# A change to a kernel

A Trainium2 kernel in raw Bass. Each change is traced through the code before it is run; then its result is given, and at the end why.

## The inputs

From the reference program:

~~~python
kernel_name = 'mk_vit_tower_d1_tok_img1024_r4_202159'
~~~

The reference program's inputs, by name, type and shape:

~~~text
x: float32 [64, 3, 96, 96]
L0_tok_ln1_g: float32 [768]
L0_tok_ln1_b: float32 [768]
L0_tok_W_proj: float32 [768, 256]
L0_tok_b_proj: float32 [256]
L0_tok_ln2_g: float32 [256]
L0_tok_ln2_b: float32 [256]
L0_tok_cls_token: float32 [1, 1, 256]
L0_tok_pos_emb: float32 [1, 37, 256]
L0_attn_Wq: float32 [256, 256]
L0_attn_bq: float32 [256]
L0_attn_Wk: float32 [256, 256]
L0_attn_bk: float32 [256]
L0_attn_Wv: float32 [256, 256]
L0_attn_bv: float32 [256]
L0_ffn_router_w: float32 [256, 8]
L0_ffn_router_b: float32 [8]
L0_ffn_w1: float32 [8, 256, 1024]
L0_ffn_b1: float32 [8, 1024]
L0_ffn_w2: float32 [8, 1024, 256]
L0_ffn_b2: float32 [8, 256]
L0_ffn_ln_g: float32 [256]
L0_ffn_ln_b: float32 [256]
~~~

## The kernel

This version passes the check below. Parts that the changes do not touch are left out, as marked.

~~~python
from contextlib import ExitStack
import concourse.bass as bass
from concourse import mybir
fp32 = mybir.dt.float32
fp32r = mybir.dt.float32r
bf16 = mybir.dt.bfloat16
i32 = mybir.dt.int32
u32 = mybir.dt.uint32
u16 = mybir.dt.uint16
ALU = mybir.AluOpType
ACT = mybir.ActivationFunctionType
AX = mybir.AxisListType
EPS = 1e-5
MASKED = -3.0e38
def rep(ap, dim, n):
    shape = list(ap.shape)
    shape[dim] = n
    return ap.broadcast_to(shape)
def vit_tower(nc, x, ln1_g, ln1_b, w_proj, b_proj, ln2_g, ln2_b, cls_token, pos_emb,
              wq_t, bq, wk_t, bk, wv_t, bv, router_w, router_b, w1, b1, w2, b2, ln_g, ln_b, out):
    IMAGES, PATCHES, PD = x.shape
    ED = w_proj.shape[1]
    L = PATCHES + 1
    PER = 128 // L
    P = 112
    TILES = -(-IMAGES // PER)
    LIVE_LAST = (IMAGES - PER * (TILES - 1)) * L
    PC = PD // 128
    EC = ED // 128
    E, _, HID = w1.shape
    HC = HID // 128
    CAP = int(IMAGES * L * 1.5 / E)
    JT = -(-CAP // P)
    SLOTS = JT * P
    COLS = E * JT
    PAD = 24
    Q = 2 * TILES
    HALF = PD // 2
    TRASH = Q * P
    WAYS = 16
    SHIFTS = [12, 8, 4, 0]
    ctx = ExitStack()
    with ctx:
        def sb(name, shape, dt=fp32):
            return ctx.enter_context(nc.sbuf_tensor(name, shape, dt))
        def sem(name):
            return ctx.enter_context(nc.semaphore(name))
        x2_rows = nc.dram_tensor("x2_rows", [TILES * P, ED], fp32, kind="Internal").ap()
        y_rows = nc.dram_tensor("y_rows", [TRASH + COLS * P, ED], fp32, kind="Internal").ap()
# ... lines 50 to 89 left out
        ZT = 14
        FILLS = -(-Q // ZT)
        zero = scratch
        GATES = PAD * P
# ... lines 94 to 96 left out
        def tiles(first, n):
            return scratch[:, first * ED:(first + n) * ED].rearrange("p (a f) -> p a f", f=ED)
# ... lines 99 to 123 left out
        H = sb("H", [P, TILES, ED])
        LG = sb("LG", [P, E, TILES])
# ... lines 126 to 137 left out
        V = sb("V", [P, E, PAD])
# ... lines 139 to 161 left out
        ok = sb("ok", [P, E, TILES])
        base1 = sb("base1", [P, E, TILES])
        aslot = sb("aslot", [P, E, TILES])
        s12 = sb("s12", [P, 2, TILES])
        hi = sb("hi", [P, Q])
        lo = sb("lo", [P, Q])
        wtok = sb("wtok", [P, 2, TILES])
        iorow = sb("iorow", [P, P])
        qidx = sb("qidx", [P, Q])
        row1 = sb("row1", [P, 1])
        iorowb = sb("iorowb", [P, P], bf16)
        ohval = sb("ohval", [P, Q, 2, COLS], bf16)
        trash = sb("trash", [P, COLS])
        drow = sb("drow", [P, COLS])
        empty = sb("empty", [P, COLS])
        kch = sb("kch", [P, COLS])
        idf = sb("idf", [P, COLS])
        gidx = sb("gidx", [P, COLS], u32)
        didx = sb("didx", [P, COLS], u32)
        WS = EC * HID
        halves = sb("halves", [128, 4 * WS + 2 * HC * SLOTS], fp32r)
        w1h, w1l = (halves[:, k * WS:(k + 1) * WS].rearrange("p (c h) -> p c h", c=EC) for k in range(2))
        w2h, w2l = (halves[:, k * WS:(k + 1) * WS].rearrange("p (k o) -> p k o", k=HC) for k in range(2, 4))
        hh, hl = (halves[:, 4 * WS + k * HC * SLOTS:4 * WS + (k + 1) * HC * SLOTS]
                  .rearrange("p (k s) -> p k s", k=HC) for k in range(2))
        highh = wproj.rearrange("p c e -> p (c e)")[:, 0:GATES // 2].bitcast(u16)
        xnTh, xnTl = (halves[:, k * PC * P:(k + 1) * PC * P] for k in range(2))
        assert 2 * PC * P <= WS
        wph, wpl = (halves[:, 4 * WS + k * PC * ED:4 * WS + (k + 1) * PC * ED]
                    .rearrange("p (c e) -> p c e", c=PC) for k in range(2))
        gst = sb("gst", [P, 2, JT], u32)
        dst = sb("dst", [P, 2, JT], u32)
        xgh = sb("xgh", [128, EC, SLOTS], fp32r)
        xgl = sb("xgl", [128, EC, SLOTS], fp32r)
        hr = wproj.rearrange("p c e -> p (c e)")[:, 0:2 * SLOTS].rearrange("p (s r) -> p s r", s=2)
        yin = halves[0:P, 0:Q * ED].bitcast(fp32).rearrange("p (q f) -> p q f", q=Q)
        ystat = sb("ystat", [P, 2, 6])
        ymv = sb("ymv", [P, 2, 2])
        yrs = sb("yrs", [P, 2, 2])
        pz = ctx.enter_context(nc.psum_tensor("pz", [128, 2, 512], fp32))
        pall = ctx.enter_context(nc.psum_tensor("pall", [128, 6, 512], fp32))
        def bank(b):
            return pz[:, b, :] if b < 2 else pall[:, b - 2, :]
        def pall_half(a, b, which):
            return pall[:, a:b, 0:4 * P].bitcast(u16).rearrange("p b (r h) -> p b r h", h=2)[:, :, :, which]
        c_w = sem("c_w"); c_g = sem("c_g"); c_a = sem("c_a"); c_l = sem("c_l"); c_pool = sem("c_pool"); c_dve = sem("c_dve"); c_pe = sem("c_pe")
        s_zero = sem("s_zero"); s_xz = sem("s_xz"); s_fill = sem("s_fill")
        x_in = [sem("x_in0"), sem("x_in1")]
        x_st = sem("x_st"); x_mv = sem("x_mv"); x_rs0 = sem("x_rs0"); x_rs = sem("x_rs"); x_nb = sem("x_nb"); x_n = sem("x_n")
        xT_ps = sem("xT_ps"); xT_sb = sem("xT_sb"); z_ps = sem("z_ps"); xT_lo = sem("xT_lo"); wp_hi = sem("wp_hi"); c_zb = sem("c_zb")
        z_st = sem("z_st"); z_mv = sem("z_mv"); z_rs0 = sem("z_rs0"); z_rs = sem("z_rs"); z_n = sem("z_n")
        h_g = sem("h_g"); h_ok = sem("h_ok")
        h_st = sem("h_st"); h_mv = sem("h_mv"); h_rs0 = sem("h_rs0"); h_rs = sem("h_rs"); x1_ok = sem("x1_ok")
        x1T_ps = sem("x1T_ps"); x1T_sb = sem("x1T_sb"); qk_ps = sem("qk_ps"); v_ps = sem("v_ps")
        qk_sb = sem("qk_sb"); v_sb = sem("v_sb"); s_ps = sem("s_ps"); s_msk = sem("s_msk"); s_nmx = sem("s_nmx")
        p_ok = sem("p_ok"); pT_ps = sem("pT_ps"); pT_sb = sem("pT_sb"); o_ps = sem("o_ps")
        r_inv = sem("r_inv"); g_h = sem("g_h"); g_st = sem("g_st"); g_mv = sem("g_mv")
        g_rs0 = sem("g_rs0"); g_rs = sem("g_rs"); x2_ok = sem("x2_ok")
        x2_out = [sem("x2_out0"), sem("x2_out1")]
        x2T_ps = sem("x2T_ps"); x2T_sb = sem("x2T_sb"); l_ps = sem("l_ps"); l_sb = sem("l_sb")
        d_seq = sem("d_seq")
        r_dl = sem("r_dl"); r_ed = sem("r_ed"); r_V = sem("r_V"); r_VT = sem("r_VT"); r_high = sem("r_high"); r_won = sem("r_won")
        r_n = sem("r_n"); r_pick = sem("r_pick"); r_thr = sem("r_thr"); r_ge = sem("r_ge"); r_pos = sem("r_pos")
        r_lo = sem("r_lo"); r_hi = sem("r_hi"); r_val = sem("r_val"); r_list = sem("r_list"); r_idx = sem("r_idx")
        w1_in = sem("w1_in"); w2_in = sem("w2_in")
        w1_hi = sem("w1_hi"); w1_lo = sem("w1_lo"); w2_hi = sem("w2_hi"); w2_lo = sem("w2_lo")
        i_st = sem("i_st")
        i_dst = sem("i_dst")
        g_in = [[sem(f"g_in{a}_{b}") for b in range(JT)] for a in range(2)]
        gT_ps = sem("gT_ps"); x_hi = sem("x_hi"); x_lo = sem("x_lo"); h_hi = sem("h_hi"); h_lo = sem("h_lo"); u_ps = sem("u_ps"); u_sb = sem("u_sb")
        y_ps = sem("y_ps"); y_free = sem("y_free"); y_sb = sem("y_sb");
        y_out = [sem("y_out0"), sem("y_out1")]
        hb = sem("hb")
        z_in = [sem("z_in0"), sem("z_in1")]
        a_ok = sem("a_ok"); c_ok = sem("c_ok"); c_st = sem("c_st"); c_mv = sem("c_mv"); c_rs0 = sem("c_rs0")
        c_rs = sem("c_rs"); c_d = sem("c_d"); u_ok = sem("u_ok"); o_ok = sem("o_ok")
        o_out = [sem("o_out0"), sem("o_out1")]
        block = ctx.enter_context(nc.Block())
        def live(t):
            return not isinstance(t, int) or 0 <= t < TILES
        def need(eng, s, n):
            if not isinstance(n, int) or n > 0:
                eng.wait_ge(s, n)
        turn = {}
        def plain(eng, *waits):
            for w, n in waits:
                need(eng, w, n)
            if not isinstance(waits[0][1], int):
                if eng.engine not in turn:
                    turn[eng.engine] = sem(f"turn_{len(turn)}")
                eng.sem_inc(turn[eng.engine], 1)
        N_W, N_G, N_A, N_L = 16 * 4, 16 * 4 * PER, 16 * 8, 16 * 4
        SKEW = 5
        STEPS = TILES + SKEW
        def pipeline(eng, step, lo_, hi_, first=0):
            assert (hi_ - lo_) % 2 == 0
            for i in range(first, lo_):
                step(i, i % 2)
            with eng.Fori(0, (hi_ - lo_) // 2) as j:
                i = j * 2 + lo_
                step(i, lo_ % 2)
                step(i + 1, (lo_ + 1) % 2)
            for i in range(hi_, STEPS):
                step(i, i % 2)
        def at(t):
            return t if isinstance(t, int) else bass.ds(t, 1)
        def tile_of(buf, t):
            if isinstance(t, int):
                return buf[:, t, :]
            return buf[:, bass.ds(t, 1), :].rearrange("p a f -> p (a f)")
        def col(buf, t):
            return buf[:, t:t + 1] if isinstance(t, int) else buf[:, bass.ds(t, 1)]
        def ycount(q, par):
            return 16 * (q // 2 + 1) if isinstance(q, int) else (q - par + 2) * 8
        def e_count(e, par, n):
            return (e // 2 + 1) * n if isinstance(e, int) else (e - par + 2) * (n // 2)
        @block.sync
        def _(sp):
            def load_x(t, par):
                n = min(PER, IMAGES - PER * t) if isinstance(t, int) else PER
                for m in range(PER):
                    if m < n:
                        src = x[PER * t + m] if isinstance(t, int) else \
                            x[bass.ds(t * PER + m, 1)].rearrange("a r f -> (a r) f")
                        sp.dma_start(xin[m * L + 1:(m + 1) * L, par, :], src).then_inc(x_in[par], 16)
            yz = y_rows[0:TRASH, :].rearrange("(p q) f -> p q f", q=Q)
            x2_v = x2_rows.rearrange("(p t) f -> p t f", t=TILES)
            sp.wait_ge(s_xz, 1)
            load_x(0, 0)
            def load(done, dst_, src):
                sp.dma_start(dst_, src).then_inc(done, 16)
            sp.wait_ge(s_zero, 1)
            for m in range(PER):
                load(c_g, g2m[m * L + 1:(m + 1) * L, :], rep(ln2_g, 0, PATCHES))
                load(c_g, posadd[m * L + 1:(m + 1) * L, :], rep(ln2_b, 0, PATCHES))
                load(c_g, posadd[m * L:m * L + 1, :], cls_token)
                load(c_g, posb[m * L:(m + 1) * L, :], pos_emb)
            load_x(1, 1)
            def step(i, par):
                t = i + 2
                if live(t):
                    need(sp, x_n, i + 1)
                    load_x(t, par)
                t = i - 4
                if live(t):
                    need(sp, x2_ok, t + 1)
                    dram = x2_v[:, at(t), :]
                    if isinstance(t, int):
                        dram = x2_v[:, t:t + 1, :]
                    sp.dma_start(dram, x2[:, par:par + 1, :]).then_inc(x2_out[par], 16)
                if isinstance(i, int) and i == 1:
                    load(c_l, lng[:, :], rep(ln_g, 0, P))
                    load(c_l, lnb[:, :], rep(ln_b, 0, P))
                    load(c_l, b1t[:, :], b1)
                    load(c_l, b2b[:, :, :].rearrange("p a b -> p (a b)"), rep(b2, 0, P))
                if isinstance(i, int) and 0 <= i - 2 < FILLS:
                    if i == 2:
                        sp.wait_ge(s_xz, 2)
                    a, b = (i - 2) * ZT, min((i - 1) * ZT, Q)
                    sp.dma_start(yz[:, a:b, :], zero[:, 0:(b - a) * ED].rearrange("p (q f) -> p q f", f=ED))\
                        .then_inc(s_fill, 16)
            pipeline(sp, step, 7, 19)
            def load_w1(e):
                src = w1[e:e + 1] if isinstance(e, int) else w1[bass.ds(e, 1)]
                sp.dma_start(w1r[:, :, :], src.rearrange("a (c p) h -> p (a c) h", p=128)).then_inc(w1_in, 16)
            def load_w2(e):
                src = w2[e:e + 1] if isinstance(e, int) else w2[bass.ds(e, 1)]
                sp.dma_start(w2r[:, :, :], src.rearrange("a (k p) o -> p (a k) o", p=128)).then_inc(w2_in, 16)
            sp.wait_ge(x_n, TILES)
            sp.wait_ge(xT_ps, TILES)
            sp.wait_ge(z_ps, TILES)
            load_w1(0)
            load_w2(0)
            sp.wait_ge(g_in[0][JT - 1], 16)
            with sp.Fori(0, E - 1) as j:
                sp.wait_ge(w1_lo, j + 1)
                load_w1(j + 1)
                sp.wait_ge(w2_lo, j * 2 + 2)
                load_w2(j + 1)
            for par in range(2):
                sp.wait_ge(y_out[par], 16 * JT * E // 2)
            y_v = y_rows[0:TRASH, :].rearrange("(p q) f -> p q f", q=Q)
            PAIRS = TILES // 2
            o_v = out[0:(TILES - 1) * PER * L, :].rearrange("(t r) f -> r t f", r=PER * L)
            def load_y(q, par):
                cols = slice(4 * q, 4 * q + 4) if isinstance(q, int) else bass.ds(q * 4, 4)
                sp.dma_start(yin[:, cols, :], y_v[:, cols, :]).then_inc(z_in[par], 16)
            def store(q, par):
                sp.wait_ge(o_ok, q * 2 + 2)
                src = yo[:, 2 * par:2 * par + 2, :]
                dst_ = o_v[:, 2 * q:2 * q + 2, :] if isinstance(q, int) else o_v[:, bass.ds(q * 2, 2), :]
                sp.dma_start(dst_[0:96, :, :], src[0:96, :, :]).then_inc(o_out[par], 16)
                sp.dma_start(dst_[96:PER * L, :, :], src[96:PER * L, :, :]).then_inc(o_out[par], 16)
            for q in range(4):
                if q >= 2:
                    sp.wait_ge(z_in[q % 2], ycount(q - 2, q % 2))
                load_y(q, q % 2)
            with sp.Fori(0, (PAIRS - 5) // 2) as j:
                for par in range(2):
                    q = j * 2 + par
                    sp.wait_ge(z_in[par], ycount(q + 2, par))
                    load_y(q + 4, par)
                    store(q, par)
            q = PAIRS - 5
            sp.wait_ge(z_in[0], ycount(q + 2, 0))
            load_y(q + 4, 0)
            for q in range(q, PAIRS - 1):
                store(q, q % 2)
            t = TILES - 2
            sp.wait_ge(o_ok, TILES)
            rows_ = PER * L
            for a, b, k in ((0, 96, 0), (96, rows_, 0), (0, 32, 1), (32, LIVE_LAST, 1)):
                sp.dma_start(out[(t + k) * rows_ + a:(t + k) * rows_ + b, :], yo[a:b, k, :]).then_inc(o_out[0], 16)
            sp.wait_ge(o_out[0], 32 * (PAIRS // 2) + 64)
            sp.wait_ge(o_out[1], 32 * (PAIRS // 2))
            for par in range(2):
                sp.wait_ge(x2_out[par], 16 * (TILES // 2))
                sp.wait_ge(y_out[par], 16 * JT * E // 2)
        @block.scalar
        def _(act):
            def load(done, dst_, src):
                nc.scalar.dma_start(dst_, src).then_inc(done, 16)
            load(c_w, wproj[:, :, :], w_proj.rearrange("(c p) e -> p c e", p=128))
            load(c_w, ln1g[:, :], ln1_g)
            load(c_w, ln1b[:, :], ln1_b)
            load(c_w, bproj[:, :], b_proj)
            act.wait_ge(c_pool, 1)
            nc.scalar.copy(ones2[:, :], onesrow[:, 0:P])
            def norm_x(t, par):
                need(act, x_nb, t + 1)
                need(act, xT_ps, t - 1)
                nc.scalar.activation(xn[:, par, :], xin[:, par, :], ACT.Identity, bias=rs[:, 0, 2:3],
                                     scale=rs[:, 0, 1:2]).then_inc(x_n, 1)
            act.wait_ge(c_w, N_W)
            for c in range(PC):
                a = nc.scalar.activation(wph[:, c, :], wproj[:, c, :], ACT.Copy, scale=ln1g[:, c:c + 1])
            a.then_inc(wp_hi, 1)
            load(c_a, wq[:, :, :], wq_t.rearrange("(c p) o -> p c o", p=128))
            load(c_a, wk[:, :, :], wk_t.rearrange("(c p) o -> p c o", p=128))
            load(c_a, wv[:, :, :], wv_t.rearrange("(c p) o -> p c o", p=128))
            load(c_a, bqk[:, 0:EC], bq)
            load(c_a, bqk[:, EC:2 * EC], bk)
            load(c_a, bvb[:, :], rep(bv, 0, P))
            load(c_a, rw[:, :, :], router_w.rearrange("(c p) e -> p c e", p=128))
            load(c_a, rbb[:, :], rep(router_b, 0, P))
            norm_x(0, 0)
            def step(i, par):
                t = i - 3
                if live(t):
                    need(act, s_nmx, t + 1)
                    need(act, pT_ps, t)
                    need(act, r_inv, t - 1)
                    nc.scalar.activation(prob[:, :], masked[:, :], ACT.Exp, bias=nmax[:, 0:1], scale=1.0 / ED,
                                         accum_out=psumr[:, (par + 1) % 2:(par + 1) % 2 + 1]).then_inc(p_ok, 1)
                t = i
                if live(t):
                    need(act, xT_ps, t + 1)
                    need(act, z_ps, t)
                    nc.scalar.copy(xnTh.rearrange("p (b r) -> p b r", b=2), pz[:, :, 0:3 * P]).then_inc(xT_sb, 1)
                if isinstance(i, int) and i == 2:
                    act.wait_ge(c_a, N_A)
                t = i - 2
                if live(t):
                    need(act, qk_ps, t + 1)
                    need(act, s_ps, t)
                    for c in range(2 * EC):
                        a = nc.scalar.activation(qkT[:, c, :], bank(3)[:, c * P:(c + 1) * P], ACT.Identity,
                                                 bias=bqk[:, c:c + 1])
                    a.then_inc(qk_sb, 1)
                t = i - 3
                if live(t):
                    need(act, pT_ps, t + 1)
                    need(act, o_ps, t)
                    nc.scalar.copy(probT[:, :], bank(5)[0:P, 0:P]).then_inc(pT_sb, 1)
                t = i + 1
                if live(t):
                    norm_x(t, (par + 1) % 2)
                t = i - 1
                if live(t):
                    need(act, x1T_ps, t + 1)
                    need(act, v_ps, t - 1)
                    nc.scalar.copy(x1T[:, (par + 1) % 2, :], bank(6)[:, 0:EC * P]).then_inc(x1T_sb, 1)
                t = i - 4
                if live(t):
                    need(act, x2T_ps, t + 1)
                    need(act, l_ps, t)
                    nc.scalar.copy(x2T[:, :], bank(4)[:, 0:EC * P]).then_inc(x2T_sb, 1)
            pipeline(act, step, 6, 20)
            act.wait_ge(r_dl, 1)
            nc.scalar.activation(ed[:, :], dl[:, :], ACT.Exp).then_inc(r_ed, 1)
            for k in range(2):
                act.wait_ge(r_VT, k + 1)
                nc.scalar.copy(highh[:, k * GATES // 2:(k + 1) * GATES // 2].rearrange("p (b r) -> p b r", b=3),
                               pall_half(3 * k, 3 * k + 3, 1)).then_inc(r_high, 1)
            act.wait_ge(c_l, N_L)
            def w1_high(e):
                act.wait_ge(w1_in, 16 * e + 16)
                need(act, u_ps, e * HC)
                nc.scalar.copy(w1h[:, :, :], w1r[:, :, :]).then_inc(w1_hi, 1)
            def w2_high(e, half):
                if half == 0:
                    act.wait_ge(w2_in, 16 * e + 16)
                    need(act, y_ps, e * JT)
                k = half * HC // 2
                nc.scalar.copy(w2h[:, k:k + HC // 2, :], w2r[:, k:k + HC // 2, :]).then_inc(w2_hi, 1)
            def x_high(e):
                act.wait_ge(gT_ps, e + 1)
                nc.scalar.copy(xgh[:, :, :], pall[:, 2:4, 0:SLOTS]).then_inc(x_hi, 1)
            def gelu(e, k):
                u = e * HC + k
                act.wait_ge(u_ps, u + 1)
                need(act, h_lo, u - 1)
                nc.scalar.activation(hr[:, k % 2, :], bank(k % 4)[:, 0:SLOTS], ACT.Gelu,
                                     bias=col(b1t, u)).then_inc(u_sb, 1)
            def expert(e, last=False):
                w2_high(e, 0)
                gelu(e, 0)
                gelu(e, 1)
                w2_high(e, 1)
                for k in range(2, HC):
                    gelu(e, k)
                if not last:
                    x_high(e + 1)
                    w1_high(e + 1)
            w1_high(0)
            nc.scalar.activation(warm[:, :], ed[:, 0:1], ACT.Gelu)
            x_high(0)
            expert(0)
            with act.Fori(0, E - 2) as j:
                expert(j + 1)
            expert(E - 1, last=True)
            def first_choice(q, par, k, first=False):
                t = q * 2 + k
                if k == 0:
                    act.wait_ge(z_in[par], ycount(q, par))
                if not first:
                    act.wait_ge(c_ok, t - 1)
                nc.scalar.activation(ya[:, k, :], tile_of(yin, t * 2), ACT.Copy,
                                     scale=col(wtok[:, 0, :], t)).then_inc(a_ok, 1)
            def scaled(q, k, first=False):
                t = q * 2 + k
                act.wait_ge(c_d, t + 1)
                act.wait_ge(c_rs, q + 1)
                if not first:
                    act.wait_ge(o_ok, t - 1)
                nc.scalar.activation(yu[:, k, :], yd[:, k, :], ACT.Copy, scale=yrs[:, 1, k:k + 1]).then_inc(u_ok, 1)
            for k in range(2):
                first_choice(0, 0, k, True)
            for k in range(2):
                first_choice(1, 1, k)
            for k in range(2):
                scaled(0, k, True)
            with act.Fori(0, (TILES // 2 - 3) // 2) as j:
                for par in range(2):
                    q = j * 2 + 1 + par
                    for k in range(2):
                        first_choice(q + 1, par, k)
                    for k in range(2):
                        scaled(q, k)
            q = TILES // 2 - 2
            for k in range(2):
                first_choice(q + 1, 0, k)
            for q in (q, q + 1):
                for k in range(2):
                    scaled(q, k)
        @block.tensor
        def _(pe):
            pe.wait_ge(c_pool, 1)
            pe.wait_ge(c_w, N_W)
            pe.wait_ge(c_dve, 1)
            for c in range(PC):
                nc.tensor.matmul(bank(2)[0:2, 0:ED], ln1bb[:, c, :], wproj[:, c, :], start=(c == 0), stop=False)
            nc.tensor.matmul(bank(2)[0:2, 0:ED], onesrow[0:1, 0:2], bproj[0:1, :], start=False, stop=True)\
                .then_inc(c_pe, 1)
            def step(i, par):
                odd = (par + 1) % 2
                t = i
                if live(t):
                    need(pe, x_n, t + 1)
                    need(pe, xT_lo, t)
                    for c in range(PC):
                        m = nc.tensor.transpose(bank(c // 3)[:, (c % 3) * P:(c % 3 + 1) * P],
                                                xn[:, par, c * 128:(c + 1) * 128], ident[0:P, 0:P])
                    m.then_inc(xT_ps, 1)
                if isinstance(i, int) and i == 2:
                    pe.wait_ge(c_a, N_A)
                t = i - 2
# ... lines 549 to 578 left out
                t = i
                if isinstance(i, int) and i == 0:
                    pe.wait_ge(c_dve, 2)
                if live(t):
# ... lines 583 to 615 left out
                if live(t):
# ... lines 617 to 622 left out
                    m.then_inc(x2T_ps, 1)
            pipeline(pe, step, 6, 22)
            pe.wait_ge(l_sb, TILES)
            pe.wait_ge(g_h, TILES)
# ... lines 627 to 652 left out
            def transposes(e, par):
                pe.wait_ge(x_lo, e) if not isinstance(e, int) else need(pe, x_lo, e)
                for j in range(JT):
                    pe.wait_ge(g_in[par][j], e_count(e, par, 16))
                    for c in range(EC):
                        m = nc.tensor.transpose(bank(4 + c)[:, j * P:(j + 1) * P],
                                                xg[:, par, j, c * 128:(c + 1) * 128], ident[0:P, 0:P])
                m.then_inc(gT_ps, 1)
# ... lines 661 to 689 left out
            expert(1, 1)
            with pe.Fori(0, (E - 4) // 2) as j:
                for par in range(2):
                    expert(j * 2 + 2 + par, par)
# ... lines 694 to 696 left out
        def _(dve):
            V_ = nc.vector
# ... lines 699 to 702 left out
            V_.memset(V[:, :, :], 0.0)
            dve.wait_ge(c_w, N_W)
            dve.wait_ge(c_pool, 1)
            V_.tensor_copy(ln1bb[:, :, :], rep(ln1b[:, :].rearrange("p (c a) -> p c a", a=1), 2, 2)).then_inc(c_dve, 1)
            def stats_x(t, par):
                need(dve, x_mv, t)
                three = 48
                if isinstance(t, int):
                    n = sum(min(PER, IMAGES - PER * s) for s in range(par, t + 1, 2))
                    dve.wait_ge(x_in[par], 16 * n)
                else:
                    dve.wait_ge(x_in[par], (t - par + 2) * (three // 2))
                for hlf in range(2):
                    m = V_.bn_stats(xstat[:, hlf, :], xin[:, par, hlf * HALF:(hlf + 1) * HALF])
                m.then_inc(x_st, 1)
                plain(dve, (x_st, t + 1), (x_nb, t))
                V_.bn_aggr(xmv[:, :], xstat[:, :, :].rearrange("p a b -> p (a b)")).then_inc(x_mv, 1)
            stats_x(0, 0)
            dve.wait_ge(wp_hi, 1)
            for c in range(PC):
                V_.scalar_tensor_tensor(wpl[:, c, :], wproj[:, c, :], ln1g[:, c:c + 1], wph[:, c, :].bitcast(fp32),
                                        ALU.mult, ALU.subtract)
            dve.wait_ge(c_pe, 1)
            V_.tensor_copy(zb[:, :], bank(2)[0:2, 0:ED]).then_inc(c_zb, 1)
            dve.wait_ge(c_zb, 1)
            V_.tensor_copy(zbh[:, :], zb[:, :]).then_inc(c_zb, 1)
            dve.wait_ge(c_zb, 2)
            V_.tensor_tensor(zb[:, :], zb[:, :], zbh[:, :].bitcast(fp32), ALU.subtract).then_inc(c_zb, 1)
            V_.tensor_scalar(zbm[:, :], zbh[:, :].bitcast(fp32), ident[0:2, 0:1], None, ALU.mult).then_inc(c_zb, 1)
            dve.wait_ge(c_zb, 4)
            V_.scalar_tensor_tensor(zbias[:, :], zb[:, :], ident[0:2, 1:2], zbm[:, :], ALU.mult, ALU.add)\
                .then_inc(c_dve, 1)
            def step(i, par):
                odd = (par + 1) % 2
                masked_t, z_t, g_t, h_t = i - 3, i - 1, i - 4, i - 1
                if live(masked_t):
                    t = masked_t
                    if isinstance(t, int) and t == 0:
                        dve.wait_ge(c_pool, 2)
                    plain(dve, (s_ps, t + 1), (p_ok, t), (s_nmx, t))
                    V_.tensor_tensor_reduce(masked[:, :], bank(5)[0:P, 0:P], amask[:, :], 1.0, MASKED,
                                            ALU.add, ALU.max, smax[:, 0:1]).then_inc(s_msk, 1)
                if live(g_t):
                    need(dve, o_ps, g_t + 1)
                    need(dve, g_h, g_t)
                    V_.reciprocal(rinv[:, :], psumr[:, par:par + 1]).then_inc(r_inv, 1)
                if live(masked_t):
                    need(dve, s_msk, masked_t + 1)
                    V_.tensor_scalar(nmax[:, :], smax[:, :], -1.0 / ED, None, ALU.mult).then_inc(s_nmx, 1)
                if live(z_t):
                    t = z_t
                    need(dve, z_rs, t + 1)
                    need(dve, h_g, t)
                    V_.tensor_scalar(zn[:, :], bank(2)[0:P, 0:ED], zmv[:, 0:1], rs[:, 1, 1:2],
                                     ALU.subtract, ALU.mult).then_inc(z_n, 1)
                if live(g_t):
                    t = g_t
                    need(dve, r_inv, t + 1)
                    V_.scalar_tensor_tensor(tile_of(H, t), bank(7)[0:P, 0:ED], rinv[:, 0:1], tile_of(H, t),
                                            ALU.mult, ALU.add).then_inc(g_h, 1)
                t = i
                if live(t):
                    need(dve, xT_sb, t + 1)
                    V_.tensor_tensor(xnTl.rearrange("p (b r) -> p b r", b=2), pz[:, :, 0:3 * P],
                                     xnTh.bitcast(fp32).rearrange("p (b r) -> p b r", b=2),
                                     ALU.subtract).then_inc(xT_lo, 1)
                if live(g_t):
                    t = g_t
                    plain(dve, (g_h, t + 1), (g_mv, t))
                    V_.bn_stats(gstat[:, :], tile_of(H, t)).then_inc(g_st, 1)
                t = i - 2
                if live(t):
                    if isinstance(t, int) and t == 0:
                        dve.wait_ge(c_a, N_A)
                    need(dve, v_ps, t + 1)
                    need(dve, o_ps, t - 1)
                    V_.tensor_tensor(v[:, par, :], bank(4)[0:P, 0:ED], bvb[:, :], ALU.add).then_inc(v_sb, 1)
                if live(g_t):
                    t = g_t
                    plain(dve, (g_st, t + 1), (x2_ok, t))
                    V_.bn_aggr(gmv[:, :], gstat[:, :]).then_inc(g_mv, 1)
                if live(h_t):
                    t = h_t
                    plain(dve, (h_ok, t + 1))
                    V_.bn_stats(hstat[:, :], tile_of(H, t)).then_inc(h_st, 1)
                t = i - 5
                if live(t):
                    need(dve, l_ps, t + 1)
                    V_.tensor_tensor(LG[:, :, at(t)] if not isinstance(t, int) else LG[:, :, t:t + 1],
                                     bank(7)[0:P, 0:E].rearrange("p (e a) -> p e a", a=1),
                                     rbb[:, :].rearrange("p (e a) -> p e a", a=1), ALU.add).then_inc(l_sb, 1)
                if live(h_t):
                    t = h_t
                    plain(dve, (h_st, t + 1), (x1_ok, t))
                    V_.bn_aggr(hmv[:, :], hstat[:, :]).then_inc(h_mv, 1)
                if isinstance(i, int) and i == 0:
                    stats_x(1, 1)
                t = i + 2
                if live(t):
                    stats_x(t, par)
                t = i - 1
                if live(t):
                    need(dve, h_rs, t + 1)
                    need(dve, x1T_ps, t - 1)
                    V_.tensor_scalar(x1[:, odd, :], tile_of(H, t), hmv[:, 0:1], rs[:, 2, 1:2],
                                     ALU.subtract, ALU.mult).then_inc(x1_ok, 1)
                t = i - 4
                if live(t):
                    need(dve, g_rs, t + 1)
                    need(dve, x2T_ps, t - 1)
                    if isinstance(t, int):
                        need(dve, x2_out[par], 16 * (t // 2))
                    else:
                        need(dve, x2_out[par], (t - par) * 8)
                    V_.tensor_scalar(x2[:, par, :], tile_of(H, t), gmv[:, 0:1], rs[:, 3, 1:2],
                                     ALU.subtract, ALU.mult).then_inc(x2_ok, 1)
                if isinstance(i, int) and i == 0:
                    dve.wait_ge(c_g, N_G)
                    V_.tensor_tensor(posb[:, :], posb[:, :], posadd[:, :], ALU.add).then_inc(c_dve, 1)
                if isinstance(i, int) and i == 1:
                    V_.memset(zero[:, :], 0.0).then_inc(s_xz, 1)
                if isinstance(i, int) and i == 6:
                    dve.wait_ge(c_pool, 4)
                    V_.tensor_scalar(thi[:, 0:1], pidx[:, :], WAYS - 1, None, ALU.bitwise_and).then_inc(c_zb, 1)
                    dve.wait_ge(c_zb, 5)
                    V_.tensor_copy(way[:, :], thi[:, 0:1]).then_inc(c_zb, 1)
                    dve.wait_ge(c_zb, 6)
                    for k, sh in enumerate(SHIFTS):
                        unit, nxt = 2.0 ** sh, 2.0 ** SHIFTS[k + 1] if k + 1 < len(SHIFTS) else 0.0
                        V_.tensor_scalar(nextd[:, k:k + 1], way[:, :], nxt - unit, -unit, ALU.mult, ALU.add)
                t = i
                if live(t):
                    need(dve, z_ps, t + 1)
                    need(dve, z_n, t)
                    V_.bn_stats(zstat[:, :], bank(2)[0:P, 0:ED]).then_inc(z_st, 1)
                t = i
                if live(t):
                    plain(dve, (z_st, t + 1))
                    V_.bn_aggr(zmv[:, :], zstat[:, :]).then_inc(z_mv, 1)
            pipeline(dve, step, 7, 19)
            seq = 0
            def link(inst):
                nonlocal seq
                seq += 1
                inst.then_inc(d_seq, 1)
                dve.wait_ge(d_seq, seq)
            def over_e(a):
                return a.rearrange("p e t -> p t e")
            def per_tile(a):
                return rep(a.rearrange("p (a t) -> p a t", a=1), 1, E)
            dve.wait_ge(l_sb, TILES)
            scores = LG
            for k, oh in enumerate((oh1, oh2)):
                link(V_.tensor_reduce(m12[:, k, :], over_e(scores[:, :, :]), AX.X, ALU.max))
                link(V_.tensor_tensor(eqm[:, :, :], scores[:, :, :], per_tile(m12[:, k, :]), ALU.is_equal))
                link(V_.tensor_tensor(eqm[:, :, :], eqm[:, :, :], erev[:, :, :], ALU.mult))
                link(V_.tensor_reduce(f12[:, k, :], over_e(eqm[:, :, :]), AX.X, ALU.max))
                link(V_.tensor_tensor(oh[:, :, :], eqm[:, :, :], per_tile(f12[:, k, :]), ALU.is_equal))
                if k == 0:
                    link(V_.scalar_tensor_tensor(lg2[:, :, :].rearrange("p e t -> p (e t)"),
                                                 oh1[:, :, :].rearrange("p e t -> p (e t)"), MASKED,
                                                 LG[:, :, :].rearrange("p e t -> p (e t)"), ALU.mult, ALU.add))
                    scores = lg2
            V_.tensor_tensor(dl[:, :], m12[:, 1, :], m12[:, 0, :], ALU.subtract).then_inc(r_dl, 1)
            dve.wait_ge(r_ed, 1)
            link(V_.tensor_scalar(dl[:, :], ed[:, :], 1.0, None, ALU.add))
            link(V_.reciprocal(gate[:, 0, :], dl[:, :]))
            link(V_.tensor_tensor(gate[:, 0, :], gate[:, 0, :], valid[:, :], ALU.mult))
            link(V_.tensor_tensor(gate[:, 1, :], gate[:, 0, :], ed[:, :], ALU.mult))
            V_.tensor_tensor(V[:, :, 0:TILES], oh1[:, :, :], per_tile(gate[:, 0, :]), ALU.mult)
            link(V_.tensor_tensor(V2[:, :, :], oh2[:, :, :], per_tile(gate[:, 1, :]), ALU.mult))
            link(V_.tensor_tensor(V[:, :, 0:TILES], V[:, :, 0:TILES], V2[:, :, :], ALU.add))
            dve.wait_ge(s_fill, 16 * FILLS)
            for k in range(2):
                t0, t1 = k * PAD // 2, (k + 1) * PAD // 2
                V_.tensor_copy(vrep[:, t0:t1, :].rearrange("p t (e w) -> p t e w", w=WAYS),
                               rep(V[:, :, t0:t1].rearrange("p e (t a) -> p t e a", a=1), 3, WAYS)).then_inc(r_V, 1)
            R4 = len(SHIFTS)
            def search(half, gates):
                link(V_.tensor_scalar(cand[:, half * R4:half * R4 + 1], way[:, :], 2.0 ** SHIFTS[0], None, ALU.mult))
                for k, sh in enumerate(SHIFTS):
                    r = half * R4 + k
                    link(V_.tensor_scalar(junk, gates, cand[:, r:r + 1], None, ALU.is_ge, ALU.add,
                                          accum_out=cnt[:, 0:1]))
                    if half == 0:
                        V_.tensor_scalar(won[:, :], cnt[:, 0:1], CAP - 0.5, None, ALU.is_ge).then_inc(r_won, 1)
                    else:
                        V_.tensor_scalar(won[:, :], cnt[:, 0:1], cnt[:, 1:2], CAP - 0.5, ALU.add, ALU.is_ge)\
                            .then_inc(r_won, 1)
                    link(V_.tensor_tensor(known[:, r % 2:r % 2 + 1], cand[:, r:r + 1], nextd[:, k:k + 1], ALU.add))
                    dve.wait_ge(r_n, r + 1)
                    to = cand[:, r + 1:r + 2] if k + 1 < R4 else thalf[:, half:half + 1]
# ... lines 895 to 939 left out
            BIG = 1.5 * 2.0 ** 23
# ... lines 941 to 964 left out
            def h_split(e, k):
                u = e * HC + k
                dve.wait_ge(u_sb, u + 1)
                V_.tensor_copy(hh[:, k, :], hr[:, k % 2, :]).then_inc(h_hi, 1)
                dve.wait_ge(h_hi, u + 1)
                V_.tensor_tensor(hl[:, k, :], hr[:, k % 2, :], hh[:, k, :].bitcast(fp32), ALU.subtract)\
                    .then_inc(h_lo, 1)
            def x_low(e):
                dve.wait_ge(x_hi, e + 1)
                V_.tensor_tensor(xgl[:, :, :], pall[:, 2:4, 0:SLOTS], xgh[:, :, :].bitcast(fp32), ALU.subtract)\
                    .then_inc(x_lo, 1)
            def w1_low(e):
                dve.wait_ge(w1_hi, e + 1)
                V_.tensor_tensor(w1l[:, :, :], w1r[:, :, :], w1h[:, :, :].bitcast(fp32), ALU.subtract)\
                    .then_inc(w1_lo, 1)
            def take_y(e, par, first, last):
                if not first:
                    dve.wait_ge(y_out[par], e_count(e, par, 16 * JT) - 16 * JT)
                for j in range(JT):
                    if j == 1 and not last:
                        w1_low(e + 1)
                    dve.wait_ge(y_ps, e * JT + j + 1)
                    b2e = b2b[:, e, :] if isinstance(e, int) else b2b[:, bass.ds(e, 1), :].rearrange("p a f -> p (a f)")
                    V_.tensor_tensor(y[:, par, j, :], bank(6 + j % 2)[0:P, 0:ED], b2e, ALU.add).then_inc(y_sb, 1)
            def expert(e, par, first=False, last=False):
                for k in range(HC):
                    h_split(e, k)
                if not last:
                    x_low(e + 1)
                take_y(e, par, first, last)
# ... lines 995 to 998 left out
            expert(1, 1, first=True)
            with dve.Fori(0, (E - 4) // 2) as j:
                for par in range(2):
                    expert(j * 2 + 2 + par, par)
# ... lines 1003 to 1027 left out
            summed(0, 0, True)
            with dve.Fori(0, (TILES // 2 - 1) // 2) as j:
                for par in range(2):
                    summed(j * 2 + 1 + par, 1 - par)
        @block.gpsimd
        def _(pool):
            G = nc.gpsimd
            p_seq = sem("p_seq")
            seq = 0
            def link(inst):
                nonlocal seq
                seq += 1
                inst.then_inc(p_seq, 1)
                pool.wait_ge(p_seq, seq)
# ... lines 1042 to 1047 left out
            for m in range(PER):
                lo_, hi_ = m * L, (m + 1) * L
                blk = amask[:, lo_:hi_]
                link(G.memset(blk, 0.0))
                link(G.affine_select(out=blk, in_=blk, compare_op=ALU.is_ge, fill=MASKED, base=-lo_,
                                     pattern=[[0, L]], channel_multiplier=1))
                link(G.affine_select(out=blk, in_=blk, compare_op=ALU.is_ge, fill=MASKED, base=hi_ - 1,
                                     pattern=[[0, L]], channel_multiplier=-1))
            G.affine_select(out=amask[:, :], in_=amask[:, :], compare_op=ALU.not_equal, fill=MASKED, base=0,
                            pattern=[[-1, P]], channel_multiplier=1).then_inc(c_pool, 1)
            pool.wait_ge(c_pool, 2)
            def rstd(slot, mv, ready, n, mid, done):
                plain(pool, (ready, n))
                G.tensor_scalar(rs[:, slot, 0:1], mv[:, 1:2], EPS, None, ALU.add).then_inc(mid, 1)
                need(pool, mid, n)
                G.tensor_tensor(rs[:, slot, 1:2], rs[:, slot, 0:1], neghalf[:, :], ALU.pow).then_inc(done, 1)
            def scale_x(t):
                rstd(0, xmv, x_mv, t + 1, x_rs0, x_rs)
                plain(pool, (x_rs, t + 1))
                G.tensor_scalar(rs[:, 0, 2:3], xmv[:, 0:1], rs[:, 0, 1:2], -1.0, ALU.mult, ALU.mult).then_inc(x_nb, 1)
            scale_x(0)
            def masks_table():
                G.memset(onesf[:, :], 1.0)
                link(G.memset(onesb[:, :], 1.0))
                G.affine_select(out=below[:, :], in_=onesb[:, :], compare_op=ALU.is_gt, fill=0.0, base=0,
                                pattern=[[1, 128]], channel_multiplier=-1)
                g3 = grp[:, :].rearrange("p (e w) -> p e w", w=WAYS)
                link(G.affine_select(out=g3, in_=onesb[:, :].rearrange("p (e w) -> p e w", w=WAYS), compare_op=ALU.is_ge,
                                     fill=0.0, base=0, pattern=[[-WAYS, E], [0, WAYS]], channel_multiplier=1))
                link(G.affine_select(out=g3, in_=g3, compare_op=ALU.is_ge, fill=0.0, base=WAYS - 1,
                                     pattern=[[WAYS, E], [0, WAYS]], channel_multiplier=-1))
                G.affine_select(out=pick[:, :], in_=onesf[:, 0:E], compare_op=ALU.is_equal, fill=0.0, base=0,
                                pattern=[[-WAYS, E]], channel_multiplier=1).then_inc(c_pool, 1)
            def live_table():
                link(G.memset(valid[:, :], 1.0))
                G.affine_select(out=valid[:, TILES - 1:TILES], in_=valid[:, TILES - 1:TILES], compare_op=ALU.is_gt,
                                fill=0.0, base=LIVE_LAST, pattern=[[0, 1]], channel_multiplier=-1)
                G.affine_select(out=valid[:, 0:TILES - 1], in_=valid[:, 0:TILES - 1], compare_op=ALU.is_gt,
                                fill=0.0, base=PER * L, pattern=[[0, TILES - 1]], channel_multiplier=-1)
                G.memset(keep0[:, :, :], 1.0)
                link(G.memset(row1[:, :], 0.0))
                G.memset(keep0[:, :, 0:1], 0.0)
            def index_table():
                f = dict(allow_small_or_imprecise_dtypes=True)
                G.iota(erev[:, :, :], [[-1, E], [0, TILES]], base=E, channel_multiplier=0, **f)
                G.iota(base1[:, :, :], [[SLOTS, E], [0, TILES]], base=1, channel_multiplier=0, **f)
                G.iota(iorow[:, :], [[1, P]], base=0, channel_multiplier=0, **f)
                G.iota(iorowb[:, :], [[1, P]], base=0, channel_multiplier=0, **f)
                G.iota(qidx[:, :], [[1, 2], [2, TILES]], base=0, channel_multiplier=0, **f)
                G.iota(trash[:, :], [[P, COLS]], base=TRASH + Q, channel_multiplier=1, **f)
                G.iota(row1[:, :], [[0, 1]], base=1, channel_multiplier=1, **f)
                G.iota(pidx[:, :], [[0, 1]], base=0, channel_multiplier=1).then_inc(c_pool, 1)
            def step(i, par):
                t = i - 1
                if live(t):
                    need(pool, z_n, t + 1)
                    if isinstance(t, int) and t == 0:
                        pool.wait_ge(c_g, N_G)
                        pool.wait_ge(c_dve, 3)
                    G.tensor_tensor(tile_of(H, t), zn[:, :], g2m[:, :], ALU.mult).then_inc(h_g, 1)
                    plain(pool, (h_g, t + 1))
                    G.tensor_tensor(tile_of(H, t), tile_of(H, t), posb[:, :], ALU.add).then_inc(h_ok, 1)
                t = i - 4
                if live(t):
                    need(pool, x2_ok, t)
                    rstd(3, gmv, g_mv, t + 1, g_rs0, g_rs)
                t = i - 1
                if live(t):
                    need(pool, x1_ok, t)
                    rstd(2, hmv, h_mv, t + 1, h_rs0, h_rs)
                if isinstance(i, int) and i == 0:
                    pool.wait_ge(x_n, 1)
                    scale_x(1)
                t = i + 2
                if live(t):
                    need(pool, x_n, t)
                    scale_x(t)
                if isinstance(i, int) and 2 <= i < 5:
                    (masks_table, live_table, index_table)[i - 2]()
                t = i
                if live(t):
                    rstd(1, zmv, z_mv, t + 1, z_rs0, z_rs)
            pipeline(pool, step, 7, 19)
            pool.wait_ge(x2_ok, TILES)
            pool.wait_ge(c_l, N_L)
            with pool.Fori(0, TILES) as t:
                G.tensor_tensor(tile_of(H, t), tile_of(H, t), lnb[:, :], ALU.add).then_inc(hb, 1)
            pool.wait_ge(r_hi, 1)
# ... lines 1136 to 1141 left out
            def icol(buf, e):
                return buf[:, e * JT:(e + 1) * JT] if isinstance(e, int) else buf[:, bass.ds(e * JT, JT)]
            def gather(e, par):
                need(pool, gT_ps, e - 1)
                G.tensor_copy(gst[:, par, :], icol(gidx, e)).then_inc(i_st, 1)
                plain(pool, (i_st, e + 1))
                for j in range(JT):
                    pool.indirect_dma_start(
                        xg[:, par, j, :], None, x2_rows,
                        bass.IndirectOffsetOnAxis(ap=gst[:, par, j:j + 1], axis=0)).then_inc(g_in[par][j], 16)
            def w2_low(e):
                for half in range(2):
                    pool.wait_ge(w2_hi, e * 2 + half + 1)
                    k = half * HC // 2
                    G.tensor_tensor(w2l[:, k:k + HC // 2, :], w2r[:, k:k + HC // 2, :],
                                    w2h[:, k:k + HC // 2, :].bitcast(fp32), ALU.subtract).then_inc(w2_lo, 1)
            def scatter(e, par):
                for j in range(JT):
                    plain(pool, (y_sb, e * JT + j + 1))
                    if j == 0:
                        G.tensor_copy(dst[:, par, :], icol(didx, e)).then_inc(i_dst, 1)
                        plain(pool, (i_dst, e + 1))
                    pool.indirect_dma_start(
                        y_rows, bass.IndirectOffsetOnAxis(ap=dst[:, par, j:j + 1], axis=0),
                        y[:, par, j, :], None).then_inc(y_out[par], 16)
            def serve(e, par, more=True):
                w2_low(e)
                if more:
                    gather(e + 2, par)
                scatter(e, par)
# ... lines 1172 to 1177 left out
            serve(1, 1)
            with pool.Fori(0, (E - 4) // 2) as j:
                for par in range(2):
                    serve(j * 2 + 2 + par, par)
# ... lines 1182 to 1184 left out
            def finish(q, par, first=False):
# ... lines 1186 to 1191 left out
                G.tensor_tensor(yrs[:, 1, :], yrs[:, 0, :], rep(neghalf[:, :], 1, 2), ALU.pow).then_inc(c_rs, 1)
                if not (isinstance(q, int) and q < 2):
                    pool.wait_ge(o_out[par], 32 * (q // 2) if isinstance(q, int) else (q - par) * 16)
                for k in range(2):
# ... lines 1196 to 1200 left out
            finish(2, 0)
            with pool.Fori(0, (TILES // 2 - 3) // 2) as j:
                for par in range(2):
                    finish(j * 2 + 3 + par, 1 - par)
def kernel(**inputs):
    import numpy as np
    import concourse.bacc as bacc
    from concourse.bass_utils import run_bass_kernel_spmd
    a = {k: np.asarray(v_) for k, v_ in inputs.items()}
    B, C, S, _ = a["x"].shape
    ED = a["L0_tok_W_proj"].shape[1]
    n = round((a["L0_tok_pos_emb"].shape[1] - 1) ** 0.5)
    p = S // n
    E, D, HID = a["L0_ffn_w1"].shape
# ... lines 1215 to 1231 left out
    ins = [nc.dram_tensor(k, v_.shape, mybir.dt.from_np(v_.dtype), kind="ExternalInput").ap()
           for k, v_ in arrays.items()]
    out = nc.dram_tensor("out", (B * (n * n + 1), ED), fp32, kind="ExternalOutput").ap()
# ... lines 1235 to 1238 left out
~~~

## The check

Each version is built for the chip and then run in the instruction-level simulator with its race detector on. The run must end, and the outputs must be finite and agree with the reference within bounds. A version can fail by a data race, a semaphore race, a deadlock, NaN or inf, wrong values, a read of memory that it has not written, or a refusal by the build. The simulator fills memory that was never written with NaN and refuses most reads of bytes that still belong to an earlier tile.

## Change 1, to the kernel above

~~~diff
--- before.py
+++ after.py
@@ -254,13 +254,12 @@
         SKEW = 5
         STEPS = TILES + SKEW
         def pipeline(eng, step, lo_, hi_, first=0):
-            assert (hi_ - lo_) % 2 == 0
+            assert (hi_ - lo_) % 4 == 0
             for i in range(first, lo_):
                 step(i, i % 2)
-            with eng.Fori(0, (hi_ - lo_) // 2) as j:
-                i = j * 2 + lo_
-                step(i, lo_ % 2)
-                step(i + 1, (lo_ + 1) % 2)
+            with eng.Fori(0, (hi_ - lo_) // 4) as j:
+                for k in range(4):
+                    step(j * 4 + lo_ + k, (lo_ + k) % 2)
             for i in range(hi_, STEPS):
                 step(i, i % 2)
         def at(t):
@@ -446,7 +445,7 @@
                     need(act, x2T_ps, t + 1)
                     need(act, l_ps, t)
                     nc.scalar.copy(x2T[:, :], bank(4)[:, 0:EC * P]).then_inc(x2T_sb, 1)
-            pipeline(act, step, 6, 20)
+            pipeline(act, step, 6, 18)
             act.wait_ge(r_dl, 1)
             nc.scalar.activation(ed[:, :], dl[:, :], ACT.Exp).then_inc(r_ed, 1)
             for k in range(2):
@@ -795,8 +794,6 @@
                     t = h_t
                     plain(dve, (h_st, t + 1), (x1_ok, t))
                     V_.bn_aggr(hmv[:, :], hstat[:, :]).then_inc(h_mv, 1)
-                if isinstance(i, int) and i == 0:
-                    stats_x(1, 1)
                 t = i + 2
                 if live(t):
                     stats_x(t, par)
~~~

### Trace

1. The diff, hunk by hunk.
 - `pipeline`: the assertion goes from `% 2` to `% 4`. The `Fori` trip count goes from `(hi_ - lo_) // 2` to `// 4`, with four step bodies per trip at index `j * 4 + lo_ + k` and parity `(lo_ + k) % 2`. It is used by sync, scalar, tensor, vector and gpsimd.
 - Scalar call: `pipeline(act, step, 6, 20)` becomes `(6, 18)`. It touches the loop/peel split of the scalar queue only.
 - Vector `step`: the lines `if isinstance(i, int) and i == 0:` / `stats_x(1, 1)` are removed. They touch `xin[:, 1]`, `xstat`, `xmv`, and the semaphores `x_in[1]`, `x_st`, `x_nb`, `x_mv`.

2. The new assertion. Calls printed: sync 7..19 gives 12, scalar 6..18 gives 12, tensor 6..22 gives 16, vector 7..19 gives 12, gpsimd 7..19 gives 12. All are multiples of four, so the assertion holds everywhere. The old scalar range 6..20 gives 14, which would have failed, so the second hunk is required by the first.

3. Do the loops visit every index once, in order, with the right parity? For the vector queue, `range(0, 7)` peels 0 to 6, and the loop has 12 // 4 = 3 trips. Trip 0 gives 7, 8, 9, 10 with parities 1, 0, 1, 0. Trip 1 gives 11 to 14, and trip 2 gives 15 to 18. The tail starts at 19. For scalar, trips cover 6..9, 10..13, 14..17 with parities 0, 1, 0, 1, and the tail starts at 18. For tensor, four trips cover 6..21. The step of four preserves parity because `j * 4` is even, so `(lo_ + k) % 2` equals `i % 2` in every body. Order and coverage are unchanged.

4. Does moving scalar indices 18 and 19 from the loop to the tail change their meaning? In the loop `live(t)` returns true for a non-integer; in the tail it tests `0 <= t < TILES`. The tensor loop, whose range the change leaves alone, runs `t = i` up to 21 as live, so TILES is at least 22. At i = 18 and 19 the scalar body uses t from i - 4 = 14 up to i + 1 = 20, all below 22, so all sections stay live. Waits with integers take the same values as their register forms. The tail branches guarded by `isinstance(i, int)` test i == 2 only, so nothing extra fires. This hunk closes.

5. Register expressions in the unrolled bodies. In `stats_x` the loop form waits `x_in[par] >= (t - par + 2) * 24`. At t = 9 (i = 7, par 1) that is 10 * 24 = 240: loads 1, 3, 5, 7, 9 at three DMAs of 16 each give 5 * 48 = 240. At t = 12 (i = 10, par 0) it is 14 * 24 = 336, and loads 0, 2, ..., 12 are seven, 7 * 48 = 336. For `x2_out[par]` the wait is `(t - par) * 8`; at t = 4, par 0 it is 32, matching the stores for t = 0 and 2. The k offset changes no formula, since each takes only t and par.

6. The added bodies also contain `plain`, which issues a turn increment when the first wait is not an integer. Does doubling the bodies per trip matter? `turn` has one semaphore per engine, `eng.sem_inc(turn[eng.engine], 1)`, and no printed line waits on it. More increments per trip with half the trips give the same total. The loop hunk has no finding from the printed lines; parts of the tensor step are left out, and its indices stay as before.

7. Now the removed lines. Question: who performs the statistics of tile 1? Calls to `stats_x` on the vector queue are `stats_x(0, 0)` before the steps, the removed `stats_x(1, 1)`, and `t = i + 2` / `stats_x(t, par)` in each step. The smallest t from the last form is 0 + 2 = 2. Its `live(t)` guard does not bring t = 1, because `pipeline` starts at `first=0` and the call passes no other `first`. So tile 1 is never handled by a printed line, and the part of the vector step is printed in full.

8. The counts by hand. `stats_x(0, 0)`: `need(dve, x_mv, t)` with 0 emits no wait; `x_in[0]` is waited for; two `bn_stats`, the second incrementing `x_st` to 1; `plain(dve, (x_st, 1), (x_nb, 0))`; then `bn_aggr` with `.then_inc(x_mv, 1)`, so x_mv = 1.

9. Vector step(0): masked_t = -3, g_t = -4, z_t and h_t = -1 are not live. The `t = i` section waits `xT_sb >= 1` and writes `xnTl`. Is that reachable? Gpsimd runs `scale_x(0)` on `x_mv >= 1`, incrementing `x_nb` to 1; scalar `norm_x(0, 0)` waits `x_nb >= 1` and increments `x_n` to 1; tensor waits `x_n >= 1`, transposes, and increments `xT_ps`; scalar copies and increments `xT_sb` to 1. So the vector queue gets past this. Next comes `stats_x(2, 0)`.

10. Its first line is `need(dve, x_mv, t)` with t = 2, which emits a wait for `x_mv >= 2`. The only increment of `x_mv` is the `bn_aggr` in `stats_x`, on this same vector queue. One has been issued; the next stands behind this wait. The Trainium skill states that the vector queue is strict FIFO, so the later `bn_aggr` cannot pass the wait. The value stays at 1 and the queue blocks for ever.

11. Could another engine supply the second count? Gpsimd step(0) does `pool.wait_ge(x_n, 1)` and `scale_x(1)`, whose `rstd` has `plain(pool, (x_mv, 2))`: it is a waiter on the same count. Scalar reaches `norm_x(1, 1)` at i = 0 and needs `x_nb >= 2`, which comes from that `scale_x(1)`. Tensor at i = 1 needs `x_n >= 2`. Sync at i = 1 needs `x_n >= 2` for the load of tile 3. All of them stop behind the vector wait.

12. Does a race come earlier? Before the stop, sync loads tile 1 into `xin[:, 1]`, which no issued instruction reads, and tile 2 into `xin[:, 0]` after `x_n >= 1`. The last reader of slot 0, the activation of `norm_x(0, 0)`, carries that increment, and the statistics of tile 0 precede it through x_mv and x_nb. `xstat` and `xmv` are not rewritten. No unordered pair appears among the printed accesses.

13. Weighing: the loop rewrite and the scalar split come out equivalent in order, parity and counts. The removed block takes with it the one increment that carries `x_mv` from 1 to 2, and the next vector wait asks for 2. That stop is certain on every schedule and falls within the first step, before any output is written. The forecast is a deadlock.

Verdict before the run: it deadlocks (chance of passing: 2 in 100).

### Result

The version deadlocked.

~~~text
DeadlockException: Deadlock detected!
simulate(): machine quiescent with 9 timeline(s) still parked — deadlock:
  Core 0: DVE waits for an instruction of its own.
  The program has branches, so an instruction said to be still to come may never run.
  Core 0: DVE is stuck at I-3136 (EventSemaphore, just before kernel.py:715): x_mv (Sem113) is 1 and must be >= 2. DVE I-3141 (BNStatsAggregate, kernel.py:718) would add 1, but comes 4 instructions after this wait, on the same engine; 11 more instructions would add to it.
  Core 0: PE is stuck at I-1162 (EventSemaphore, just before kernel.py:542): x_n (Sem117) is 1 and must be >= 2. ACT I-427 (Activation, kernel.py:392) would add 1, but ACT is stuck at it; 12 more instructions would add to it.
  Core 0: PL is stuck at I-4770 (TensorScalarPtr, kernel.py:1058): x_mv (Sem113) is 1 and must be >= 2. DVE I-3141 (BNStatsAggregate, kernel.py:718) would add 1, but comes 4 instructions after I-3136, where DVE is stuck; 11 more instructions would add to it.
  Core 0: ACT is stuck at I-427 (Activation, kernel.py:392): x_nb (Sem116) is 1 and must be >= 2. PL I-4774 (TensorScalarPtr, kernel.py:1064) would add 1, but comes 2 instructions after I-4770, where PL is stuck; 12 more instructions would add to it.
  Core 0: SP is stuck at I-77 (DMACopy, kernel.py:285): x_n (Sem117) is 1 and must be >= 2. ACT I-427 (Activation, kernel.py:39
~~~

## Trying a fix

Steps 7 and 10 found this fault: with `stats_x(1, 1)` gone, DVE's wait for `x_mv` (Sem113) >= 2 in `stats_x(2, 0)` finds 1, and its own I-3141 stands 4 instructions behind. PL, ACT, PE and SP wait down the chain of step 11; the SP line is cut.

~~~diff
--- before.py
+++ after.py
@@ -795,4 +795,6 @@
                     plain(dve, (h_st, t + 1), (x1_ok, t))
                     V_.bn_aggr(hmv[:, :], hstat[:, :]).then_inc(h_mv, 1)
+                if isinstance(i, int) and i == 0:
+                    stats_x(1, 1)
                 t = i + 2
                 if live(t):
~~~

The restored call supplies the missing count: tile 1 takes `x_mv` from 1 to 2 before `stats_x(2, 0)` asks for 2, and `scale_x(1)` can follow. Its own waits, `x_mv` >= 1 and `x_in[1]`, are met by then. The fourfold loops keep order, parity and totals in the printed lines. What remains is a second fault hidden behind the early stop, in the longer loop bodies or in the left-out tensor lines, for instance a form that depends on the split; this looks unlikely. Chance of passing: 93 in 100.

The patched version passed the check.

The run confirms that `x_mv` reaches 2 in time and that the fourfold loops and scalar's `(6, 18)` pass together; the hunks were not tested singly, and the patched version was not run on a chip. The patch cures the fault and gives up only the removal. The forecast's "are met by then" is false for `x_in[1]`: nothing orders those loads before the call, and its wait covers them. The call also waits for `x_st` >= 2, which its own `bn_stats` supplies, and for `x_nb` >= 1, which the chain of step 9 has already raised.

## Why change 1 failed

The rule that decides the case is in the code: a wait whose only increments stand behind it on the same engine's queue never ends. The Trainium skill's page "PSUM — Partial Sum Buffer" calls VectorE's queue strict FIFO.

Before the change, the call `stats_x(1, 1)` stood in step 0 ahead of `stats_x(2, 0)`, so each tile's statistics raised the count that the next tile's first wait asks for. A chip would hang too (not run), since the count cannot arrive there either.

The trace in hindsight. The verdict of deadlock was right. Steps 7 to 10 decided it, and step 11's chain through Pool, ACT, PE and SP matches the message. Recounted: the spans 12, 12, 16, 12, 12 divide by four; 5 * 48 = 240 and 7 * 48 = 336 agree with the register waits. Steps 5 and 6 rested in part on left-out lines of the tensor step; the patched version keeps the unrolled loops and passes, which settles that for the simulator only. Step 12's absence of an earlier race agrees with the deadlock being what was reported.

To carry over. When a call is removed from a software pipeline, list the tile indices the remaining calls still cover, and check each counted wait against the increments that can arrive without it: those ahead of it on its own engine, and those that other engines can reach while it waits.
